# A change to a kernel

A Trainium2 kernel in raw Bass. Each change is traced through the code before it is run; then its result is given, and at the end why.

## The inputs

From the reference program:

~~~python
kernel_name = 'mk_conv_attn_hybrid_d2_conv_nchw512_r4_4478a4'
~~~

The reference program's inputs, by name, type and shape:

~~~text
x: float32 [2, 128, 16, 16]
L0_conv_log_A: float32 [16]
L0_conv_dt_w: float32 [16]
L0_conv_dt_b: float32 []
L0_conv_ln_w: float32 [16, 16]
L0_conv_ln_b: float32 [16, 16]
L1_attn_w_qkv: float32 [384, 128]
L1_attn_w_out: float32 [128, 128]
L1_attn_b_out: float32 [128]
~~~

## The kernel

This version passes the check below. Parts that the changes do not touch are left out, as marked.

~~~python
import math
from contextlib import ExitStack
import concourse.bass as bass
from concourse import mybir
F32 = mybir.dt.float32
F16 = mybir.dt.float16
BF16 = mybir.dt.bfloat16
U32 = mybir.dt.uint32
I32 = mybir.dt.int32
ALU = mybir.AluOpType
ACT = mybir.ActivationFunctionType
AX_X = mybir.AxisListType.X
P = 128
B, C, HW = 2, 128, 256
D = 16
HALVES = HW // P
NT = B * HALVES
ROWS = P // D
GROUP = C // 32
HEADS, HD = 8, 16
HG = 4
NG = B * HEADS // HG
VW = 32
EPS = 1e-5
FIELD = 1 << 16
DECAY = -math.log(0.9)
LO, OUT_LO, SHL, SHR = 16, 32, 39, 40
WIN = 4
LN_EXP_SET = 6
WARM_X, WARM_Z, WARM_SCAN, WARM_PV, WARM_OUT = 9, 1, 5, 8, 7
SHIFT_UNIT = 256.0
SHIFT_PAIR = 1.4451980835487744e+17
SP_CAP = 30.0
def conv_attn_ffn(nc, x, log_A, dt_w, dt_b, ln_w, ln_b, w_qkv, w_out, b_out, out):
    with ExitStack() as ctx:
        def sb(name, shape, dt=F32):
            return ctx.enter_context(nc.sbuf_tensor(name, shape, dt))
        def sem(name):
            return ctx.enter_context(nc.semaphore(name))
        x_sb = sb("x_sb", [P, B, HW])
        wqkv_sb = sb("wqkv_sb", [P, 3, P])
        wout_sb = sb("wout_sb", [P, P])
# ... lines 43 to 47 left out
        wT = sb("wT", [P, 3, P])
        woutT = sb("woutT", [P, 2, P])
        pcol = sb("pcol", [P, 5])
        dtw_blocks = sb("dtw_blocks", [P, ROWS])
# ... lines 52 to 57 left out
        ident = sb("ident", [P, P])
# ... lines 59 to 88 left out
        t1 = sb("t1", [P, NT, C])
        t1b = sb("t1b", [P, NT, C])
        tst = sb("tst", [P, NT, 6])
        tmv = sb("tmv", [P, NT, 2])
# ... lines 93 to 95 left out
        xtT = sb("xtT", [P, NT * P])
        parts = sb("parts", [P, NT, 2, HEADS, 4, HD], F16)
        stacks = sb("stacks", [P, 2, HEADS, NT * P], F16)
        qT, kT = stacks[:, 0, :, :], stacks[:, 1, :, :]
        v_aug = sb("v_aug", [P, NT, HEADS, VW])
        negmax = sb("negmax", [P, NG, HALVES, HG])
        mparts = sb("mparts", [P, NG, HALVES, HG, VW], F16)
        probs = sb("probs", [P, B * HEADS, HALVES, HW])
        pvq = sb("pvq", [P, NG, HW // VW, VW])
        rsum = sb("rsum", [P, NG, HW // VW])
        on = sb("on", [P, NG, HW // VW, VW])
        oT = sb("oT", [P, NG, HW])
        t2 = sb("t2", [P, NT, C])
        fst = sb("fst", [P, NT, 6])
        fmv = sb("fmv", [P, NT, 2])
        fln = sb("fln", [P, NT])
        frs = sb("frs", [P, NT])
        centred = sb("centred", [P, NT, SHR + 1])
        raised = sb("raised", [P, NT, SHR + 1])
        bar = sb("bar", [P, NT])
        one_frs = sb("one_frs", [P, NT])
        neg_frs = sb("neg_frs", [P, NT])
        neg_fm = sb("neg_fm", [P, NT])
        above = sb("above", [P, NT, SHR + 1])
        t3 = sb("t3", [P, NT, C])
        lift = sb("lift", [P, NT])
        turn = sb("turn", [P, NT])
# ... lines 123 to 138 left out
        ps = ctx.enter_context(nc.psum_tensor("ps", [P, 8, 512], F32))
        xhT_ps, aT_ps, y0T_ps = ps[:, 0:2, 0:HW], ps[:, 2:6:2, 0:HW], ps[:, 3:6:2, 0:HW]
        w_ps = ps[:, 6, :]
        g_ps = ps[:, 7, 0:6].rearrange("p (b k) -> p b k", k=3)
        pcol_ps = ps[:, 5, 0:5]
        xcT_ps = ps[:, 2:6:2, 0:HW]
        z_ps = [ps[:, 3, HW + D * b:HW + D * (b + 1)] for b in range(B)]
        kb_ps = ps[:, 5, HW:HW + D]
        xtT_ps = ps[:, 0:6:5, 0:HW]
        qkv_ps = ps[:, 2:6, :]
        stacks_ps = [ps[:, bank, :].bitcast(F16).rearrange("p (o a t) -> p o a t", o=2, a=2) for bank in (6, 7, 6, 6)]
        s1_ps = [ps[:, 0, :], ps[:, 1, :]]
        s2_ps = [ps[:, 2:4, :], ps[:, 4:6, :]]
        woutT_ps = ps[:, 7, 0:2 * P]
        mT_ps = ps[:, 7, 0:HW // 2].bitcast(F16)
        pv_ps = [ps[:, bank, 0:HW] for bank in (6, 6, 6, 7)]
        proj_ps = [ps[:, 0, 0:HW].rearrange("p (t c) -> p t c", c=C), ps[:, 0:2, HW:HW + C]]
        y_ps = [ps[:, 4, 0:HW].rearrange("p (t c) -> p t c", c=C), ps[:, 4:6, HW:HW + C]]
        s_x = sem("x_in")
        s_wqkv, s_wout, s_params, s_bc, s_bout = sem("wqkv_in"), sem("wout_in"), sem("params_in"), sem("bc_in"), sem("bout_in")
        s_ident, s_gavg, s_consts, s_pad = sem("ident"), sem("gavg"), sem("consts"), sem("pads")
        s_pool = sem("pool_step")
        s_dve = sem("dve_step")
        s_act = sem("act_step")
        s_gst, s_gps, s_rsin, s_rs = sem("gstats"), sem("gavg_done"), sem("rs_in"), sem("rs_ready")
        s_y0c, s_negmu, s_xcv, s_xca, s_y0 = sem("y0_coefs"), sem("negmu"), sem("xc_dve"), sem("xc_act"), sem("y0_ready")
        s_xcTp, s_xcT, s_diag, s_kb = sem("xcT_done"), [sem(f"xcT{b}_ready") for b in range(B)], sem("diag_ready"), sem("kb_done")
        s_ones, s_zr = sem("ones_ready"), sem("z_ready")
        s_xhT, s_y0T, s_pcolT, s_wTp = sem("xhT_done"), sem("y0T_done"), sem("pcolT_done"), sem("wT_done")
# ... lines 168 to 175 left out
        s_t1, s_tmv, s_trs, s_xt = sem("t1_ready"), sem("tvar_ready"), sem("trs_ready"), sem("xt_ready")
        s_xtTp, s_xtT, s_qkv = sem("xtT_done"), sem("xtT_ready"), sem("qkv_done")
        s_hi, s_v, s_lo = sem("hi_ready"), sem("v_ready"), sem("lo_ready")
        s_dup = sem("lo_copied")
        s_hi0, s_hi1 = sem("first_highs"), sem("second_highs")
        s_stacks, s_even, s_odd = sem("stacks_done"), sem("even_stacks"), sem("odd_stacks")
        s_even0, s_odd0 = sem("first_even_stacks"), sem("first_odd_stacks")
        s_s1, s_max, s_mp, s_mT = sem("s1_done"), sem("max_ready"), sem("mparts_ready"), sem("mT_done")
        s_mre, s_mro = sem("even_shifts"), sem("odd_shifts")
        s_s2, s_exp, s_pv, s_oT = sem("s2_done"), sem("exp_done"), sem("pv_done"), sem("oT_ready")
        s_pvq, s_rsum, s_on = sem("pvq_ready"), sem("rsum_ready"), sem("on_ready")
        s_wpad, s_wo, s_woT = sem("wout_padded"), sem("woutT_done"), sem("woutT_ready")
        s_proj, s_t2 = sem("proj_done"), sem("t2_ready")
        s_nfm, s_eqz = sem("t3_coefs"), sem("one_hots_zeroed")
        s_above, s_hot = sem("channels_tested"), sem("hot_fields_ready")
        s_t1b, s_fmv, s_frs = sem("t1b_ready"), sem("fvar_ready"), sem("frs_ready")
        s_t3, s_eq2 = sem("t3_ready"), sem("one_hots_ready")
        s_yT, s_y, s_out = sem("yT_done"), [sem(f"out{b}_ready") for b in range(B)], sem("out_done")
        block = ctx.enter_context(nc.Block())
        def twice(v):
            return v.rearrange("p (h d) -> p h d", d=HD).unsqueeze(2).broadcast_to([P, HEADS, 2, HD])
        def tiles(b):
            return range(HALVES * b, HALVES * (b + 1))
        def group_stacks(g, e):
            b, pair = g // 2, 2 * (g % 2)
            return stacks[:].rearrange("p o (a e) t -> p o a e t", e=2)[:, :, pair:pair + 2, e, HW * b:HW * (b + 1)]
        @block.sync
        def _(sp):
            xv = x.rearrange("b c h w -> c b (h w)")
            sp.dma_start(x_sb[:], xv).then_inc(s_x, 16)
            sp.dma_start(wqkv_sb[:], w_qkv.rearrange("(k p) h -> p k h", p=P)).then_inc(s_wqkv, 16)
            sp.dma_start(wout_sb[:], w_out).then_inc(s_wout, 16)
            yv = out.rearrange("b c h w -> c b (h w)")
            for b in range(B):
                sp.wait_ge(s_y[b], (1, HALVES)[b])
                sp.dma_start(yv[:, b, :], y_sb[:, b, :]).then_inc(s_out, 16)
            sp.wait_ge(s_out, 16 * B)
        @block.gpsimd
        def _(pool):
            given = {}
            def link(*many, s=s_pool):
                for ins in many:
                    given[s] = given.get(s, 0) + 1
                    ins.then_inc(s, 1)
                pool.wait_ge(s, given[s])
# ... lines 221 to 249 left out
            for e in range(2):
                free = slice(P // 2 * (1 - e), P // 2 * (2 - e))
                pool.wait_ge(s_kz, e + 1)
                if e == 0:
                    pool.wait_ge(s_xnv, HALVES)
                    pool.wait_ge(s_wmean, 1)
                    pool.tensor_tensor(wc[:], wqkv_sb[:], wmean[:].unsqueeze(2).broadcast_to([P, 3, P]), ALU.subtract)\
                        .then_inc(s_wc, 1)
                    pool.wait_ge(s_wc, 1)
                for a in range(2):
                    row = P // 2 * (1 - e) + VW * a
                    link(pool.memset(kv[row:row + 2, :, a, e, :].bitcast(F32), SHIFT_PAIR), s=s_pad)
                link(pool.memset(qT.rearrange("p (a e) t -> p a e t", e=2)[free, :, e, :].bitcast(F32), 0.0), s=s_pad)
            def second_lows(t):
                pool.wait_ge(s_lo, t + 1)
                low = parts[:, t, :, :, 3, :]
                slot = parts[:, t, 0, :, 2, :]
                both = bass.AP(slot.tensor, slot.offset, [slot.ap[0], [HEADS * 4 * HD - HD, 2], [4 * HD, HEADS], [1, HD]])
                pool.tensor_copy(both, low).then_inc(s_dup, 1)
            link(pool.memset(mparts[:].bitcast(F32), 0.0), s=s_pad)
            second_lows(0)
            second_lows(1)
            pool.wait_ge(s_trs, 2)
            for t in tiles(1):
                pool.tensor_scalar(xt[:, t, :], t1[:, t, :], tmv[:, t, 0:1], trs[:, t:t + 1],
                                   ALU.subtract, ALU.mult).then_inc(s_xt, 1)
            pool.wait_ge(s_dup, 2)
            pool.wait_ge(s_xt, 2)
            link(pool.memset(wout_pad[:], 0.0))
            pool.wait_ge(s_wout, 16)
            pool.tensor_copy(wout_pad[:].rearrange("p g j w -> p (g j) w")[:, :, 0:HD],
                             wout_sb[:].rearrange("p (h d) -> p h d", d=HD)).then_inc(s_wpad, 1)
            pool.wait_ge(s_wpad, 1)
            link(pool.iota(qmk[:], pattern=[[1, HW]], base=0, channel_multiplier=-1,
                           allow_small_or_imprecise_dtypes=True))
            link(pool.tensor_scalar(qmk[:], qmk[:], 0.0, 0.0, ALU.max, ALU.add), s=s_consts)
            link(pool.iota(iota_i[:], pattern=[[1, D]], base=0, channel_multiplier=0,
                      allow_small_or_imprecise_dtypes=True), s=s_consts)
            link(pool.iota(index_less_16[:], pattern=[[1, D]], base=-D, channel_multiplier=0,
                      allow_small_or_imprecise_dtypes=True), s=s_consts)
            for k in range(2):
                link(pool.tensor_scalar(hot_at[:, k, :], iota_i[:], float(FIELD << 4 * k), 2.0, ALU.mult, ALU.add),
                     s=s_consts)
                link(pool.memset(mask_at[:, k:k + 1], float((FIELD << 4 * k) * (D - 1) + 2)), s=s_consts)
            link(pool.memset(flip[:].bitcast(F32), 0.0), s=s_consts)
            link(pool.tensor_scalar(ident2[:], ident16[:], 2.0, 0.0, ALU.mult, ALU.add), s=s_consts)
            pool.memset(eq2[:], 0.0).then_inc(s_eqz, 1)
            second_lows(2)
            second_lows(3)
            pool.wait_ge(s_bout, 16)
            for b in range(B):
                pool.wait_ge(s_t1, b + 1)
                for t in tiles(b):
                    pool.tensor_tensor(t1b[:, t, :], t1[:, t, :], bout_bc[:], ALU.add).then_inc(s_t1b, 1)
            for g in range(NG - 1):
                pool.wait_ge(s_rsum, g + 1)
                pool.tensor_tensor(on[:, g, :, :], pvq[:, g, :, :],
                                   rsum[:, g, :].unsqueeze(2).broadcast_to([P, HW // VW, VW]), ALU.mult)\
                    .then_inc(s_on, 1)
            for b in range(B):
                ts = slice(HALVES * b, HALVES * (b + 1))
                if b == 1:
                    pool.wait_ge(s_rsum, NG)
                    pool.tensor_tensor(on[:, NG - 1, :, :], pvq[:, NG - 1, :, :],
                                       rsum[:, NG - 1, :].unsqueeze(2).broadcast_to([P, HW // VW, VW]), ALU.mult)\
                        .then_inc(s_on, 1)
                pool.wait_ge(s_frs, b + 1)
                link(pool.tensor_scalar(neg_frs[:, ts], frs[:, ts], -1.0, 0.0, ALU.mult, ALU.add),
                     pool.tensor_scalar(one_frs[:, ts], frs[:, ts], 1.0, 0.0, ALU.add, ALU.add))
                pool.tensor_tensor(neg_fm[:, ts], fmv[:, ts, 0], neg_frs[:, ts], ALU.mult).then_inc(s_nfm, 1)
                pool.wait_ge(s_above, b + 1)
                link(pool.tensor_scalar(lift[:, ts], above[:, ts, SHL], 0.5, 0.5, ALU.mult, ALU.add))
                pool.tensor_tensor(hot[:, ts, :, :], hot_at[:].unsqueeze(1).broadcast_to([P, HALVES, 2, D]),
# ... lines 323 to 325 left out
        def _(act):
# ... lines 327 to 332 left out
            act.dma_start(params[4:5, :].rearrange("p (r d) -> p r d", d=D),
                          dt_w.rearrange("(a r d) -> a r d", a=1, r=1).broadcast_to([1, ROWS, D]))\
               .then_inc(s_params, 16)
            act.dma_start(loga_bc[:], log_A.rearrange("(a d) -> a d", a=1).broadcast_to([P, D])).then_inc(s_bc, 16)
            act.dma_start(dtb_bc[:], dt_b.broadcast_to([P, 1])).then_inc(s_bc, 16)
            act.dma_start(bout_bc[:], b_out.rearrange("(a d) -> a d", a=1).broadcast_to([P, P])).then_inc(s_bout, 16)
            steps = [0]
            def link(ins):
                steps[0] += 1
                ins.then_inc(s_act, 1)
                act.wait_ge(s_act, steps[0])
            act.wait_ge(s_pcolT, 1)
            act.copy(pcol[:], pcol_ps).then_inc(s_pcol, 1)
            act.wait_ge(s_negmu, 1)
            act.activation(xc[:, 1, :], x_sb[:, 1, :], ACT.Identity, bias=negmu[:, 1:2]).then_inc(s_xca, 1)
            act.wait_ge(s_xcTp, 1)
            act.copy(xcT[:, 0, :], xcT_ps[:, 0, :]).then_inc(s_xcT[0], 1)
# ... lines 350 to 354 left out
            def y0_part(b):
                act.wait_ge(s_y0c, 2)
                act.activation(y0[:, b, :], x_sb[:, b, :], ACT.Identity, bias=neg_ms[:, b:b + 1],
                               scale=one_s[:, b:b + 1]).then_inc(s_y0, 1)
            y0_part(0)
            act.wait_ge(s_min, 1)
            link(act.activation(sp_exp[:], sp_min[:], ACT.Exp))
            act.activation(sp_ln[:], sp_exp[:], ACT.Ln, bias=1.0).then_inc(s_spl, 1)
            act.wait_ge(s_spa, 1)
            for b in range(B):
# ... lines 365 to 369 left out
            for h in range(HALVES):
                act.activation(xn[:, HALVES + h, :], xhT_ps[:, 1, P * h:P * (h + 1)], ACT.Identity,
                               bias=pcol[:, 2 + h:3 + h], scale=pcol[:, h:h + 1]).then_inc(s_xna, 1)
            act.wait_ge(s_wTp, 1)
            act.mul(wT[:, 0, :], w_ps[:, 0:P], 1.0 / (math.sqrt(HD) * DECAY)).then_inc(s_wT, 1)
            act.copy(wT[:, 1:3, :], w_ps[:, P:3 * P].rearrange("p (k h) -> p k h", k=2)).then_inc(s_wT, 1)
            def by_channel(b):
                act.wait_ge(s_xtTp, b + 1)
                act.copy(xtT[:, HW * b:HW * (b + 1)], xtT_ps[:, b, :]).then_inc(s_xtT, 1)
            def high_parts(t):
                act.wait_ge(s_qkv, t + 1)
                if t < HALVES:
                    act.activation(parts[:, t, :, :, 0, :].rearrange("p o h d -> p (o h) d"),
                                   qkv_ps[:, t, 0:2 * P].rearrange("p (g d) -> p g d", d=HD), ACT.Identity,
                                   scale=trs[:, t:t + 1]).then_inc(s_hi0, 1)
                    return
                act.copy(parts[:, t, 0, :, 0:2, :], twice(qkv_ps[:, t, 0:P])).then_inc(s_hi, 1)
                act.copy(parts[:, t, 1, :, 0:4:2, :], twice(qkv_ps[:, t, P:2 * P])).then_inc(s_hi, 1)
            def second_highs(t):
                act.wait_ge(s_hi0, t + 1)
                slot = parts[:, t, 0, :, 1, :]
                both = bass.AP(slot.tensor, slot.offset, [slot.ap[0], [HEADS * 4 * HD + HD, 2], [4 * HD, HEADS], [1, HD]])
                act.copy(both, parts[:, t, :, :, 0, :]).then_inc(s_hi1, 1)
# ... lines 393 to 404 left out
            def v_part(t):
                act.wait_ge(s_lo, t + 1)
                if t == 0:
                    act.wait_ge(s_pad, 1)
                values = qkv_ps[:, t, 2 * P:3 * P].rearrange("p (h d) -> p h d", d=HD)
                if t < HALVES:
                    act.activation(v_aug[:, t, :, 0:HD], values, ACT.Identity, scale=trs[:, t:t + 1]).then_inc(s_v, 1)
                else:
                    act.copy(v_aug[:, t, :, 0:HD], values).then_inc(s_v, 1)
            def even_stacks(g):
                act.wait_ge(s_stacks, g + 1)
                if g == 0:
                    for a in range(2):
                        act.copy(group_stacks(g, 0)[0:P // 2, :, a, :], stacks_ps[g][0:P // 2, :, a, :])\
                           .then_inc(s_even0, 1)
                    return
                act.copy(group_stacks(g, 0)[0:P // 2], stacks_ps[g][0:P // 2]).then_inc(s_even, 1)
            def even_shifts(g):
                act.wait_ge(s_mT, g + 1)
                act.copy(qT.rearrange("p (a e) t -> p a e t", e=2)[P // 2:P, 2 * (g % 2):2 * (g % 2) + 2, 0,
                                                                      HW * (g // 2):HW * (g // 2 + 1)],
                         mT_ps[P // 2:P, :].unsqueeze(1).broadcast_to([P // 2, 2, HW])).then_inc(s_mre, 1)
            def token_scale(b):
                act.wait_ge(s_fmv, 2 * b + 2)
                link(act.activation(fln[:, 2 * b:2 * b + 2], fmv[:, 2 * b:2 * b + 2, 1], ACT.Ln, bias=EPS))
                act.activation(frs[:, 2 * b:2 * b + 2], fln[:, 2 * b:2 * b + 2], ACT.Exp, scale=-0.5)\
                   .then_inc(s_frs, 1)
            def plus_normalised(b):
                act.wait_ge(s_nfm, b + 1)
                for t in tiles(b):
                    act.activation(t3[:, t, :], t2[:, t, :], ACT.Identity, bias=neg_fm[:, t:t + 1],
                                   scale=one_frs[:, t:t + 1]).then_inc(s_t3, 1)
            def exponentials(c):
                act.wait_ge(s_s2, c + 1)
                act.activation(probs[:, 2 * c:2 * c + 2, :, :].rearrange("p h k q -> p (h k q)"),
                               s2_ps[c % 2].rearrange("p a n -> p (a n)"), ACT.Exp, scale=DECAY)\
                   .then_inc(s_exp, 1)
            even_stacks(0)
            by_channel(1)
            even_stacks(1)
            high_parts(2)
            v_part(0)
            v_part(1)
            high_parts(3)
            act.wait_ge(s_wo, 1)
            act.copy(woutT[:].rearrange("p g c -> p (g c)"), woutT_ps).then_inc(s_woT, 1)
            v_part(2)
            v_part(3)
# ... lines 453 to 471 left out
        def _(dve):
            steps = [0]
            def link(*many):
                for ins in many:
                    steps[0] += 1
                    ins.then_inc(s_dve, 1)
                dve.wait_ge(s_dve, steps[0])
            dve.memset(warm[:], 0.0).then_inc(s_warm, 1)
            for e in range(2):
# ... lines 481 to 485 left out
            link(*[dve.bn_aggr(cmv[:, b, 0:2], cst[:, b, :]) for b in range(B)])
            dve.tensor_scalar(negmu[:], cmv[:, :, 0], -1.0, None, ALU.mult).then_inc(s_negmu, 1)
            for b in range(B):
                dve.scalar_tensor_tensor(cmv[:, b, 2:3], cmv[:, b, 0:1], cmv[:, b, 0:1], cmv[:, b, 1:2],
                                         ALU.mult, ALU.add).then_inc(s_gst, 1)
            dve.tensor_scalar(xc[:, 0, :], x_sb[:, 0, :], cmv[:, 0, 0:1], None, ALU.subtract).then_inc(s_xcv, 1)
            dve.wait_ge(s_gps, 1)
            link(dve.tensor_copy(gmv[:], g_ps))
# ... lines 494 to 500 left out
            dve.wait_ge(s_rs, 1)
            dve.tensor_scalar(one_s[:], rs[:, 0, :], 1.0, None, ALU.add).then_inc(s_y0c, 1)
            dve.scalar_tensor_tensor(neg_ms[:], gmv[:, :, 0], -1.0, rs[:, 0, :], ALU.mult, ALU.mult)\
               .then_inc(s_y0c, 1)
# ... lines 505 to 511 left out
            dve.wait_ge(s_zr, B)
            dve.tensor_scalar(sp_min[:], sp_z[:], SP_CAP, None, ALU.min).then_inc(s_min, 1)
            dve.wait_ge(s_wqkv, 16)
            link(dve.tensor_reduce(wsum[:], wqkv_sb[:], AX_X, ALU.add))
            dve.tensor_scalar(wmean[:], wsum[:], 1.0 / P, None, ALU.mult).then_inc(s_wmean, 1)
            def norm_channels(h):
                dve.wait_ge(s_pcol, 1)
                dve.wait_ge(s_xhT, 1)
                dve.tensor_scalar(xn[:, h, :], xhT_ps[:, 0, P * h:P * (h + 1)], pcol[:, h:h + 1], pcol[:, 2 + h:3 + h],
                                  ALU.mult, ALU.add).then_inc(s_xnv, 1)
            norm_channels(0)
            dve.wait_ge(s_spl, 1)
# ... lines 524 to 528 left out
            def scan(b):
                dve.wait_ge(s_aT, b + 1)
                dve.wait_ge(s_xna if b else s_xnv, 2)
                for t in tiles(b):
                    dve.tensor_tensor_scan(hs[:, t, :], aT_ps[:, b, P * (t % 2):P * (t % 2 + 1)], xn[:, t, :], 0.0,
                                           ALU.mult, ALU.add).then_inc(s_scan, 1)
            def add_y0(b):
                dve.wait_ge(s_y0T, b + 1)
                dve.wait_ge(s_scan, 2 * b + 2)
                dve.tensor_tensor(t1[:, 2 * b:2 * b + 2, :], y0T_ps[:, b, :].rearrange("p (t c) -> p t c", c=C),
                                  hs[:, 2 * b:2 * b + 2, :], ALU.add).then_inc(s_t1, 1)
                dve.wait_ge(s_t1, b + 1)
                for t in tiles(b):
                    dve.bn_stats(tst[:, t, :], t1[:, t, :]).then_inc(s_tst, 1)
            def aggregate(b):
                for t in tiles(b):
                    dve.wait_ge(s_tst, t + 1)
                    dve.bn_aggr(tmv[:, t, :], tst[:, t, :]).then_inc(s_tmv, 1)
# ... lines 547 to 552 left out
            def low_parts(t):
                if t < HALVES:
                    dve.wait_ge(s_hi0, t + 1)
                    dve.wait_ge(s_trs, 1)
                    dve.scalar_tensor_tensor(parts[:, t, :, :, 3, :].rearrange("p o h d -> p (o h) d"),
                                             qkv_ps[:, t, 0:2 * P].rearrange("p (g d) -> p g d", d=HD),
                                             trs[:, t:t + 1],
                                             parts[:, t, :, :, 0, :].rearrange("p o h d -> p (o h) d"),
                                             ALU.mult, ALU.subtract).then_inc(s_lo, 1)
                    return
                dve.wait_ge(s_hi, 2 * (t - HALVES) + 2)
                dve.tensor_tensor(parts[:, t, :, :, 3, :],
                                  qkv_ps[:, t, 0:2 * P].rearrange("p (o h d) -> p o h d", o=2, d=HD),
                                  parts[:, t, :, :, 0, :], ALU.subtract).then_inc(s_lo, 1)
            def odd_stacks(g):
                dve.wait_ge(s_stacks, g + 1)
                if g == 0:
                    for a in range(2):
                        dve.tensor_copy(group_stacks(g, 1)[P // 2:P, :, a, :], stacks_ps[g][P // 2:P, :, a, :])\
                           .then_inc(s_odd0, 1)
                    return
                dve.tensor_copy(group_stacks(g, 1)[P // 2:P], stacks_ps[g][P // 2:P]).then_inc(s_odd, 1)
            def odd_shifts(g):
                dve.wait_ge(s_mT, g + 1)
                dve.tensor_copy(qT.rearrange("p (a e) t -> p a e t", e=2)[0:P // 2, 2 * (g % 2):2 * (g % 2) + 2, 1,
                                                                             HW * (g // 2):HW * (g // 2 + 1)],
                                mT_ps[0:P // 2, :].unsqueeze(1).broadcast_to([P // 2, 2, HW])).then_inc(s_mro, 1)
            def by_query(g):
                dve.wait_ge(s_pv, g + 1)
                dve.transpose(pvq[:, g, :, :].rearrange("p a w -> p (a w)"), pv_ps[g]).then_inc(s_pvq, 1)
            def invert(g):
                dve.wait_ge(s_pvq, g + 1)
                dve.reciprocal(rsum[:, g, :], pvq[:, g, :, HD]).then_inc(s_rsum, 1)
            def by_dim(g):
                dve.wait_ge(s_on, g + 1)
                dve.transpose(oT[:, g, :], on[:, g, :, :].rearrange("p a w -> p (a w)")).then_inc(s_oT, 1)
            def residual(b):
                dve.wait_ge(s_proj, b + 1)
                dve.wait_ge(s_t1b, 2 * b + 2)
                dve.tensor_tensor(t2[:, 2 * b:2 * b + 2, :], proj_ps[b],
                                  t1b[:, 2 * b:2 * b + 2, :], ALU.add).then_inc(s_t2, 1)
            def token_stats(b):
                dve.wait_ge(s_t2, b + 1)
                link(*[dve.bn_stats(fst[:, t, :], t2[:, t, :]) for t in tiles(b)])
                for t in tiles(b):
                    dve.bn_aggr(fmv[:, t, :], fst[:, t, :]).then_inc(s_fmv, 1)
            def find_channels(b):
                ts = slice(HALVES * b, HALVES * (b + 1))
                dve.wait_ge(s_fmv, 2 * b + 2)
                link(dve.tensor_tensor(centred[:, ts, :], t2[:, ts, 0:SHR + 1],
                                       fmv[:, ts, 0].unsqueeze(2).broadcast_to([P, HALVES, SHR + 1]), ALU.subtract),
                     dve.tensor_scalar(bar[:, ts], fmv[:, ts, 1], EPS, 0.25, ALU.add, ALU.mult))
                link(dve.scalar_tensor_tensor(raised[:, ts, :], centred[:, ts, :], 0.0, centred[:, ts, :],
                                              ALU.max, ALU.mult))
                dve.tensor_tensor(above[:, ts, :], raised[:, ts, :],
                                  bar[:, ts].unsqueeze(2).broadcast_to([P, HALVES, SHR + 1]), ALU.is_gt)\
                   .then_inc(s_above, 1)
                dve.wait_ge(s_above, b + 1)
                one = above[:, ts, LO:LO + D]
                windows = bass.AP(one.tensor, one.offset, [one.ap[0], one.ap[1], [WIN, 3], [1, D]])
                link(dve.tensor_tensor(cand[:, ts, :, :], windows,
                                       index_less_16[:].unsqueeze(1).unsqueeze(1).broadcast_to([P, HALVES, 3, D]),
                                       ALU.mult),
                     dve.tensor_scalar(flip[:, ts, 2], above[:, ts, SHL], 15.0, None, ALU.add),
                     dve.scalar_tensor_tensor(turn[:, ts], above[:, ts, SHR], 0.5, above[:, ts, SHL], ALU.mult, ALU.max))
                link(dve.tensor_reduce(first[:, ts, :], cand[:, ts, :, :], AX_X, ALU.min),
                     dve.tensor_tensor(active[:, ts], turn[:, ts], above[:, ts, 0], ALU.mult))
            def look_up(b):
                ts = slice(HALVES * b, HALVES * (b + 1))
                link(dve.scalar_tensor_tensor(idx[:, ts, :], first[:, ts, :].bitcast(U32), 15, flip[:, ts, :],
                                              ALU.bitwise_and, ALU.bitwise_xor),
                     dve.tensor_tensor(mask[:, ts, :], mask_at[:].unsqueeze(1).broadcast_to([P, HALVES, 2]),
                                       active[:, ts].unsqueeze(2).broadcast_to([P, HALVES, 2]), ALU.mult))
                link(dve.scalar_tensor_tensor(val[:, ts], idx[:, ts, 1], 16.0, idx[:, ts, 0], ALU.mult, ALU.add))
                link(dve.tensor_tensor(shifted[:, ts], val[:, ts], idx[:, ts, 2], ALU.logical_shift_left))
            def one_hots(b):
                ts = slice(HALVES * b, HALVES * (b + 1))
                link(dve.scalar_tensor_tensor(field[:, ts, :], shifted[:, ts].unsqueeze(2).broadcast_to([P, HALVES, 2]), 3,
                                              mask[:, ts, :], ALU.bitwise_or, ALU.bitwise_and))
                dve.wait_ge(s_eqz, 1)
                dve.wait_ge(s_hot, b + 1)
                dve.tensor_tensor(eq2[:, ts, :, 0:D], hot[:, ts, :, :],
                                  field[:, ts, :].unsqueeze(3).broadcast_to([P, HALVES, 2, D]), ALU.is_equal)\
                   .then_inc(s_eq2, 1)
            def largest(h):
                g = h // HG
                quadrant = 2 * (1 - h % 2) + h % HG // 2
                dve.wait_ge(s_s1, h + 1)
                dve.tensor_reduce(negmax[:, g, :, quadrant], s1_ps[h % 2].rearrange("p (q k) -> p q k", q=HALVES),
                                  AX_X, ALU.max, negate=True).then_inc(s_max, 1)
                if h % HG == HG - 1:
                    dve.wait_ge(s_max, h + 1)
                    if g == 0:
                        dve.wait_ge(s_pad, 8)
                    halves = [mparts[:, g, :, :, i] for i in range(2)]
                    link(dve.tensor_scalar(halves[0], negmax[:, g, :, :], 1 / SHIFT_UNIT, None, ALU.mult))
                    dve.scalar_tensor_tensor(halves[1], negmax[:, g, :, :], 1 / SHIFT_UNIT, halves[0],
                                             ALU.mult, ALU.subtract).then_inc(s_mp, 1)
            low_parts(0)
            low_parts(1)
# ... lines 653 to 671 left out
            largest(10)
            invert(0)
            largest(11)
            largest(12)
            by_dim(0)
            odd_shifts(2)
            largest(13)
            by_query(1)
            invert(1)
            largest(14)
            by_dim(1)
            largest(15)
            residual(0)
            odd_shifts(3)
            token_stats(0)
            by_query(2)
            invert(2)
            dve.wait_ge(s_consts, 9)
            find_channels(0)
            by_dim(2)
            look_up(0)
            by_query(3)
            invert(3)
            by_dim(3)
            one_hots(0)
            residual(1)
            token_stats(1)
            find_channels(1)
            look_up(1)
            one_hots(1)
            dve.wait_ge(s_yT, NT)
            dve.tensor_copy(y_sb[:, 1, P:HW], y_ps[1][:, 1, :]).then_inc(s_y[1], 1)
        @block.tensor
        def _(pe):
            def keep_warm(n, bank=0):
                for _ in range(n):
                    pe.matmul(ps[:, bank, :], warm[:, 0:P], warm[:], start=True, stop=True)
            pe.wait_ge(s_warm, 1)
            keep_warm(WARM_X)
            pe.wait_ge(s_ident, 1)
            pe.wait_ge(s_params, 48)
            pe.transpose(pcol_ps, params[:], ident[0:5, 0:5]).then_inc(s_pcolT, 1)
            pe.wait_ge(s_gavg, 2)
            pe.wait_ge(s_gst, B)
            pe.matmul(g_ps, group_avg[:], cmv[:], start=True, stop=True).then_inc(s_gps, 1)
            for b, s_xc in enumerate((s_xcv, s_xca)):
                pe.wait_ge(s_xc, 1)
# ... lines 719 to 724 left out
            pe.matmul(kb_ps, ones[:], wdb[:, HALVES:2 * HALVES, :].rearrange("p h r -> p (h r)"),
                      start=True, stop=True).then_inc(s_kb, 1)
            for b in range(B):
                pe.wait_ge(s_xcT[b], 1)
# ... lines 729 to 738 left out
            def y0_by_token(b):
                pe.wait_ge(s_zr, B)
                pe.wait_ge(s_pcol, 1)
                pe.wait_ge(s_y0, b + 1)
                for h in range(HALVES):
                    last = pe.transpose(y0T_ps[:, b, P * h:P * (h + 1)], y0[:, b, P * h:P * (h + 1)],
                                        ident[:])
                last.then_inc(s_y0T, 1)
            def decays_by_token(b):
                pe.wait_ge(s_dec, b + 1)
                for h in range(HALVES):
                    last = pe.transpose(aT_ps[:, b, P * h:P * (h + 1)],
                                        decay[:, b, ROWS * h:ROWS * (h + 1), :].rearrange("p r c -> p (r c)"), ident[:])
                last.then_inc(s_aT, 1)
# ... lines 753 to 763 left out
            def by_channel(b):
                if b == 0:
                    pe.wait_ge(s_t1, 1)
                for t in tiles(b):
                    if b == 1:
                        pe.wait_ge(s_xt, t % 2 + 1)
                    last = pe.transpose(xtT_ps[:, b, P * (t % 2):P * (t % 2 + 1)], (t1, xt)[b][:, t, :], ident[:])
                last.then_inc(s_xtTp, 1)
            def qkv(t):
                b = t // HALVES
                pe.wait_ge(s_wT, 2)
                pe.wait_ge(s_t1, b + 1)
                pe.wait_ge(s_xtT, b + 1)
                pe.matmul(qkv_ps[:, t, 0:3 * P], xtT[:, P * t:P * (t + 1)],
                          wT[:, 0:3, :].rearrange("p k h -> p (k h)"), start=True, stop=True).then_inc(s_qkv, 1)
            by_channel(0)
            keep_warm(2, 7)
# ... lines 781 to 784 left out
            def transpose_stacks(g):
# ... lines 786 to 788 left out
                if g >= 2:
                    pe.wait_ge(s_even0 if g == 2 else s_even, 2)
                    pe.wait_ge(s_odd0 if g == 2 else s_odd, 2)
                for o in range(2):
                    for a in range(2):
# ... lines 794 to 799 left out
            def transpose_wout():
                pe.wait_ge(s_wpad, 1)
                pe.wait_ge(s_even, 1)
                pe.wait_ge(s_odd, 1)
                for g in range(2):
                    last = pe.transpose(woutT_ps[:, P * g:P * (g + 1)],
                                        wout_pad[:, g, :, :].rearrange("p j w -> p (j w)"), ident[:])
                last.then_inc(s_wo, 1)
            def scores_by_query(h):
                b, e = h // HEADS, h % HEADS
                if h < HG:
                    pe.wait_ge(s_even0, h // 2 + 1)
                    pe.wait_ge(s_odd0, h // 2 + 1)
                else:
                    pe.wait_ge(s_even, h // HG)
                    pe.wait_ge(s_odd, h // HG)
                if h == 0:
                    pe.wait_ge(s_pad, 7)
                if h >= 2:
                    pe.wait_ge(s_max, h - 1)
                for t in range(HALVES):
                    last = pe.matmul(s1_ps[h % 2][:, HW * t:HW * (t + 1)],
                                     qT[:, e, HW * b + P * t:HW * b + P * (t + 1)],
                                     kT[:, e, HW * b:HW * (b + 1)], start=True, stop=True)
                last.then_inc(s_s1, 1)
            def shift_rows(g):
                pe.wait_ge(s_mp, g + 1)
                if g == 0:
                    pe.wait_ge(s_woT, 1)
                else:
                    pe.wait_ge(s_mre, g)
                    pe.wait_ge(s_mro, g)
                for t in range(HALVES):
                    last = pe.transpose(mT_ps[:, P * t:P * (t + 1)],
                                        mparts[:, g, t, :, :].rearrange("p h w -> p (h w)"), ident16[:])
                last.then_inc(s_mT, 1)
            def scores_by_key(h):
                c, b, e = h // 2, h // HEADS, h % HEADS
                pe.wait_ge(s_mre if h % 2 == 0 else s_mro, h // HG + 1)
                if h % 2 == 0:
                    if c >= 2:
                        pe.wait_ge(s_exp, c - 1)
                    else:
                        pe.wait_ge(s_lo, HALVES * (c + 1))
                        pe.wait_ge(s_v, HALVES * (c + 1))
                        pe.wait_ge(s_consts, 2)
                for t in range(HALVES):
                    dst = s2_ps[c % 2][:, h % 2, HW * t:HW * (t + 1)]
                    pe.matmul(dst, kT[:, e, HW * b + P * t:HW * b + P * (t + 1)], qT[:, e, HW * b:HW * (b + 1)],
                              start=True, stop=False)
                    last = pe.matmul(dst[:, P * t:HW], ident16[:], qmk[:, 0:HW - P * t], start=False, stop=True)
                if h % 2 == 1:
                    last.then_inc(s_s2, 1)
            def values(g, t):
                b = g // 2
                if g == NG - 1:
                    pe.wait_ge(s_mre, NG)
                    pe.wait_ge(s_mro, NG)
                elif g > 0:
                    pe.wait_ge(s_pvq, g)
                else:
                    pe.wait_ge(s_odd, NG - 1)
                    pe.wait_ge(s_even, NG - 1)
                pe.wait_ge(s_exp, 2 * g + 2)
                for j in range(HG):
                    last = pe.matmul(pv_ps[g][VW * j:VW * (j + 1), :],
                                     v_aug[:, 2 * b + t, HG * (g % 2) + j, :], probs[:, HG * g + j, t, :],
                                     start=(t == 0), stop=(t == HALVES - 1))
                if t == HALVES - 1:
                    last.then_inc(s_pv, 1)
            def project(b):
                if b == 0:
                    pe.wait_ge(s_max, B * HEADS - 1)
                    steps = [(t, g) for t in range(HALVES) for g in range(2)]
                else:
                    pe.wait_ge(s_max, B * HEADS)
                    pe.wait_ge(s_t2, 1)
                    steps = [(t, g) for g in range(2) for t in range(HALVES)]
                for t, g in steps:
                    pe.wait_ge(s_oT, 2 * b + g + 1)
                    last = pe.matmul(proj_ps[b][:, t, :], oT[:, 2 * b + g, P * t:P * (t + 1)], woutT[:, g, :],
                                     start=(g == 0), stop=(g == 1))
                last.then_inc(s_proj, 1)
            def output(b):
                if b == 0:
                    pe.wait_ge(s_exp, B * HEADS // 2)
                else:
                    pe.wait_ge(s_y[0], 1)
                def plain(t):
                    pe.wait_ge(s_t3, 2 * b + t + 1)
                    pe.matmul(y_ps[b][:, t, :], t3[:, 2 * b + t, :], ident[:], start=True, stop=False,
                              skip_group_check=True)
                def marked(t):
                    pe.wait_ge(s_consts, 10)
                    pe.wait_ge(s_eq2, b + 1)
                    flat = eq2[:, 2 * b + t, :, :].rearrange("p k w -> p (k w)")
                    for k in range(2):
                        last = pe.matmul(y_ps[b][OUT_LO:OUT_LO + VW, t, :], flat[:, VW * k:VW * (k + 1)], ident2[:],
                                         start=False, stop=(k == 1), skip_group_check=True)
                    last.then_inc(s_yT, 1)
                if b == 0:
                    for t in range(HALVES):
                        plain(t)
                        marked(t)
                else:
                    for t in range(HALVES):
                        plain(t)
                    for t in range(HALVES):
                        marked(t)
# ... lines 909 to 928 left out
            scores_by_key(3)
            for g in range(2, NG):
                scores_by_query(HG * g)
                shift_rows(g - 1)
                scores_by_query(HG * g + 1)
                values(g - 2, 0)
                values(g - 2, 1)
                scores_by_query(HG * g + 2)
                scores_by_key(HG * g - 4)
                scores_by_key(HG * g - 3)
                scores_by_query(HG * g + 3)
                scores_by_key(HG * g - 2)
                scores_by_key(HG * g - 1)
            project(0)
            shift_rows(3)
            values(2, 0)
            values(2, 1)
            for h in range(HG * (NG - 1), HG * NG):
                scores_by_key(h)
            values(3, 0)
            values(3, 1)
            keep_warm(WARM_PV, 2)
            project(1)
            output(0)
            keep_warm(WARM_OUT, 2)
            output(1)
_INS = ["x", "L0_conv_log_A", "L0_conv_dt_w", "L0_conv_dt_b", "L0_conv_ln_w", "L0_conv_ln_b",
        "L1_attn_w_qkv", "L1_attn_w_out", "L1_attn_b_out"]
_OUTS = [((2, 128, 16, 16), "float32")]
def kernel(**inputs):
    import numpy as _np
    import concourse.bacc as _bacc
    from concourse import mybir as _mybir
    from concourse.bass_utils import run_bass_kernel_spmd as _run
    nc = _bacc.Bacc("TRN2", target_bir_lowering=False, num_devices=1)
    arrays, args = {}, []
    for name in _INS:
# ... lines 966 to 969 left out
        args.append(nc.dram_tensor(f"in_{name}_dram", a.shape, _mybir.dt.from_np(a.dtype), kind="ExternalInput").ap())
    for i, (shape, dtype) in enumerate(_OUTS):
        dt = _mybir.dt.from_np(_np.dtype(dtype))
        args.append(nc.dram_tensor(f"out_{i}_dram", shape, dt, kind="ExternalOutput").ap())
# ... lines 974 to 977 left out
~~~

## The check

Each version is built for the chip and then run in the instruction-level simulator with its race detector on. The run must end, and the outputs must be finite and agree with the reference within bounds. A version can fail by a data race, a semaphore race, a deadlock, NaN or inf, wrong values, a read of memory that it has not written, or a refusal by the build. The simulator fills memory that was never written with NaN and refuses most reads of bytes that still belong to an earlier tile.

## Change 1, to the kernel above

~~~diff
--- before.py
+++ after.py
@@ -27,7 +27,7 @@
 LO, OUT_LO, SHL, SHR = 16, 32, 39, 40
 WIN = 4
 LN_EXP_SET = 6
-WARM_X, WARM_Z, WARM_SCAN, WARM_PV, WARM_OUT = 9, 1, 5, 8, 7
+WARM_X, WARM_Z, WARM_SCAN, WARM_PV, WARM_OUT = 9, 1, 5, 5, 7
 SHIFT_UNIT = 256.0
 SHIFT_PAIR = 1.4451980835487744e+17
 SP_CAP = 30.0
@@ -105,7 +105,6 @@
         rsum = sb("rsum", [P, NG, HW // VW])
         on = sb("on", [P, NG, HW // VW, VW])
         oT = sb("oT", [P, NG, HW])
-        t2 = sb("t2", [P, NT, C])
         fst = sb("fst", [P, NT, 6])
         fmv = sb("fmv", [P, NT, 2])
         fln = sb("fln", [P, NT])
@@ -152,7 +151,7 @@
         woutT_ps = ps[:, 7, 0:2 * P]
         mT_ps = ps[:, 7, 0:HW // 2].bitcast(F16)
         pv_ps = [ps[:, bank, 0:HW] for bank in (6, 6, 6, 7)]
-        proj_ps = [ps[:, 0, 0:HW].rearrange("p (t c) -> p t c", c=C), ps[:, 0:2, HW:HW + C]]
+        proj_ps = [ps[:, 0, 0:HW].rearrange("p (t c) -> p t c", c=C), ps[:, 1:7:5, HW:HW + C]]
         y_ps = [ps[:, 4, 0:HW].rearrange("p (t c) -> p t c", c=C), ps[:, 4:6, HW:HW + C]]
         s_x = sem("x_in")
         s_wqkv, s_wout, s_params, s_bc, s_bout = sem("wqkv_in"), sem("wout_in"), sem("params_in"), sem("bc_in"), sem("bout_in")
@@ -185,9 +184,10 @@
         s_s2, s_exp, s_pv, s_oT = sem("s2_done"), sem("exp_done"), sem("pv_done"), sem("oT_ready")
         s_pvq, s_rsum, s_on = sem("pvq_ready"), sem("rsum_ready"), sem("on_ready")
         s_wpad, s_wo, s_woT = sem("wout_padded"), sem("woutT_done"), sem("woutT_ready")
-        s_proj, s_t2 = sem("proj_done"), sem("t2_ready")
+        s_proj = sem("proj_done")
         s_nfm, s_eqz = sem("t3_coefs"), sem("one_hots_zeroed")
         s_above, s_hot = sem("channels_tested"), sem("hot_fields_ready")
+        s_fst = sem("last_fstats")
         s_t1b, s_fmv, s_frs = sem("t1b_ready"), sem("fvar_ready"), sem("frs_ready")
         s_t3, s_eq2 = sem("t3_ready"), sem("one_hots_ready")
         s_yT, s_y, s_out = sem("yT_done"), [sem(f"out{b}_ready") for b in range(B)], sem("out_done")
@@ -266,7 +266,6 @@
                 slot = parts[:, t, 0, :, 2, :]
                 both = bass.AP(slot.tensor, slot.offset, [slot.ap[0], [HEADS * 4 * HD - HD, 2], [4 * HD, HEADS], [1, HD]])
                 pool.tensor_copy(both, low).then_inc(s_dup, 1)
-            link(pool.memset(mparts[:].bitcast(F32), 0.0), s=s_pad)
             second_lows(0)
             second_lows(1)
             pool.wait_ge(s_trs, 2)
@@ -279,6 +278,7 @@
             pool.wait_ge(s_wout, 16)
             pool.tensor_copy(wout_pad[:].rearrange("p g j w -> p (g j) w")[:, :, 0:HD],
                              wout_sb[:].rearrange("p (h d) -> p h d", d=HD)).then_inc(s_wpad, 1)
+            link(pool.memset(mparts[:].bitcast(F32), 0.0), s=s_pad)
             pool.wait_ge(s_wpad, 1)
             link(pool.iota(qmk[:], pattern=[[1, HW]], base=0, channel_multiplier=-1,
                            allow_small_or_imprecise_dtypes=True))
@@ -287,6 +287,8 @@
                       allow_small_or_imprecise_dtypes=True), s=s_consts)
             link(pool.iota(index_less_16[:], pattern=[[1, D]], base=-D, channel_multiplier=0,
                       allow_small_or_imprecise_dtypes=True), s=s_consts)
+            second_lows(2)
+            second_lows(3)
             for k in range(2):
                 link(pool.tensor_scalar(hot_at[:, k, :], iota_i[:], float(FIELD << 4 * k), 2.0, ALU.mult, ALU.add),
                      s=s_consts)
@@ -294,8 +296,6 @@
             link(pool.memset(flip[:].bitcast(F32), 0.0), s=s_consts)
             link(pool.tensor_scalar(ident2[:], ident16[:], 2.0, 0.0, ALU.mult, ALU.add), s=s_consts)
             pool.memset(eq2[:], 0.0).then_inc(s_eqz, 1)
-            second_lows(2)
-            second_lows(3)
             pool.wait_ge(s_bout, 16)
             for b in range(B):
                 pool.wait_ge(s_t1, b + 1)
@@ -432,7 +432,7 @@
             def plus_normalised(b):
                 act.wait_ge(s_nfm, b + 1)
                 for t in tiles(b):
-                    act.activation(t3[:, t, :], t2[:, t, :], ACT.Identity, bias=neg_fm[:, t:t + 1],
+                    act.activation(t3[:, t, :], proj_ps[b][:, t % HALVES, :], ACT.Identity, bias=neg_fm[:, t:t + 1],
                                    scale=one_frs[:, t:t + 1]).then_inc(s_t3, 1)
             def exponentials(c):
                 act.wait_ge(s_s2, c + 1)
@@ -586,20 +586,22 @@
             def by_dim(g):
                 dve.wait_ge(s_on, g + 1)
                 dve.transpose(oT[:, g, :], on[:, g, :, :].rearrange("p a w -> p (a w)")).then_inc(s_oT, 1)
-            def residual(b):
-                dve.wait_ge(s_proj, b + 1)
-                dve.wait_ge(s_t1b, 2 * b + 2)
-                dve.tensor_tensor(t2[:, 2 * b:2 * b + 2, :], proj_ps[b],
-                                  t1b[:, 2 * b:2 * b + 2, :], ALU.add).then_inc(s_t2, 1)
             def token_stats(b):
-                dve.wait_ge(s_t2, b + 1)
-                link(*[dve.bn_stats(fst[:, t, :], t2[:, t, :]) for t in tiles(b)])
+                if b == 0:
+                    dve.wait_ge(s_proj, 1)
+                    link(*[dve.bn_stats(fst[:, t, :], proj_ps[0][:, t, :]) for t in tiles(b)])
+                else:
+                    for t in tiles(1):
+                        dve.wait_ge(s_proj, t)
+                        dve.bn_stats(fst[:, t, :], proj_ps[1][:, t - HALVES, :]).then_inc(s_fst, 1)
                 for t in tiles(b):
+                    if b == 1:
+                        dve.wait_ge(s_fst, t - 1)
                     dve.bn_aggr(fmv[:, t, :], fst[:, t, :]).then_inc(s_fmv, 1)
             def find_channels(b):
                 ts = slice(HALVES * b, HALVES * (b + 1))
                 dve.wait_ge(s_fmv, 2 * b + 2)
-                link(dve.tensor_tensor(centred[:, ts, :], t2[:, ts, 0:SHR + 1],
+                link(dve.tensor_tensor(centred[:, ts, :], proj_ps[b][:, :, 0:SHR + 1],
                                        fmv[:, ts, 0].unsqueeze(2).broadcast_to([P, HALVES, SHR + 1]), ALU.subtract),
                      dve.tensor_scalar(bar[:, ts], fmv[:, ts, 1], EPS, 0.25, ALU.add, ALU.mult))
                 link(dve.scalar_tensor_tensor(raised[:, ts, :], centred[:, ts, :], 0.0, centred[:, ts, :],
@@ -681,7 +683,6 @@
             largest(14)
             by_dim(1)
             largest(15)
-            residual(0)
             odd_shifts(3)
             token_stats(0)
             by_query(2)
@@ -694,7 +695,6 @@
             invert(3)
             by_dim(3)
             one_hots(0)
-            residual(1)
             token_stats(1)
             find_channels(1)
             look_up(1)
@@ -867,19 +867,29 @@
                                      start=(t == 0), stop=(t == HALVES - 1))
                 if t == HALVES - 1:
                     last.then_inc(s_pv, 1)
-            def project(b):
-                if b == 0:
-                    pe.wait_ge(s_max, B * HEADS - 1)
-                    steps = [(t, g) for t in range(HALVES) for g in range(2)]
-                else:
-                    pe.wait_ge(s_max, B * HEADS)
-                    pe.wait_ge(s_t2, 1)
-                    steps = [(t, g) for g in range(2) for t in range(HALVES)]
-                for t, g in steps:
-                    pe.wait_ge(s_oT, 2 * b + g + 1)
-                    last = pe.matmul(proj_ps[b][:, t, :], oT[:, 2 * b + g, P * t:P * (t + 1)], woutT[:, g, :],
-                                     start=(g == 0), stop=(g == 1))
+            def add_residual(b, t):
+                pe.wait_ge(s_t1b, 2 * b + t + 1)
+                pe.matmul(proj_ps[b][:, t, :], ident[:], t1b[:, 2 * b + t, :], start=True, stop=False,
+                          skip_group_check=True)
+            def project(b, t, g):
+                pe.wait_ge(s_oT, 2 * b + g + 1)
+                return pe.matmul(proj_ps[b][:, t, :], oT[:, 2 * b + g, P * t:P * (t + 1)], woutT[:, g, :],
+                                 start=False, stop=(g == 1), skip_group_check=True)
+            def project_first():
+                pe.wait_ge(s_max, B * HEADS - 1)
+                for t in range(HALVES):
+                    add_residual(0, t)
+                    for g in range(2):
+                        last = project(0, t, g)
                 last.then_inc(s_proj, 1)
+            def project_last(g):
+                pe.wait_ge(s_max, B * HEADS)
+                for t in range(HALVES):
+                    if g == 0:
+                        add_residual(1, t)
+                    last = project(1, t, g)
+                    if g == 1:
+                        last.then_inc(s_proj, 1)
             def output(b):
                 if b == 0:
                     pe.wait_ge(s_exp, B * HEADS // 2)
@@ -939,7 +949,7 @@
                 scores_by_query(HG * g + 3)
                 scores_by_key(HG * g - 2)
                 scores_by_key(HG * g - 1)
-            project(0)
+            project_first()
             shift_rows(3)
             values(2, 0)
             values(2, 1)
@@ -947,8 +957,9 @@
                 scores_by_key(h)
             values(3, 0)
             values(3, 1)
+            project_last(0)
             keep_warm(WARM_PV, 2)
-            project(1)
+            project_last(1)
             output(0)
             keep_warm(WARM_OUT, 2)
             output(1)
~~~

### Trace

1. Hunks in order.
 - `WARM_PV` goes from 8 to 5.
 - SBUF `t2` and semaphore `s_t2` go; `s_fst` is new.
 - `proj_ps[1]` moves from banks 0,1 to `1:7:5`, which is banks 1 and 6, columns 256:384.
 - The Pool memset of `mparts` (on `s_pad`) moves below the `wout_pad` copy.
 - `second_lows(2)` and `second_lows(3)` move above the `hot_at` constants.
 - ACT `plus_normalised` now reads `proj_ps[b]` in PSUM.
 - DVE `residual` goes, and `token_stats` and `find_channels` read `proj_ps[b]`.
 - PE adds `t1b` by an identity matmul. `project` splits into `project_first`, `project_last(0)` and `project_last(1)`, with `s_proj` reaching 3.

2. Does the warm count matter? `keep_warm(WARM_PV, 2)` writes bank 2 only. The preceding `values(3, 0)` waits `s_exp` at 8, so every exponential has finished reading `s2_ps`. Five writes or eight leave the same state.

3. Does the moved memset keep its counts? The two trips of the `e` loop give 3 + 3 increments of `s_pad`. With the constants 7 (PE) and 8 (`largest`), one earlier increment is implied, matching `act.wait_ge(s_pad, 1)`. `mparts` remains the eighth, so `dve.wait_ge(s_pad, 8)` at `largest(3)` still covers it.
 The memset now sits behind `s_trs` 2, `s_dup` 2, `s_xt` 2 and `s_wout` 16. Those concern the second batch's statistics, tiles 0 and 1, and a DMA. The DVE order around `largest(0..3)` is left out, so a cycle is neither shown nor hinted at; none is assumed.

4. Can the earlier `second_lows(2)` starve something? Before it Pool has issued qmk, iota_i and index_less_16. With one hidden increment `s_consts` is 4, so PE's wait for 2 in `scores_by_key` is met. The total is 1+3+4+1+1 = 10, matching waits 9 (flip) and 10 (ident2). `s_lo` 3 and 4 need `high_parts(2)` and `high_parts(3)`, which use none of the later Pool constants. No printed cycle exists.

5. Is the accumulation in bank 0 sound? `project_first` runs t=0: residual with `start=True`, then g=0 and g=1 with `start=False`. Then t=1 does the same in columns 128:256. The second start clears the bits of bank 0, but tile 0 is already complete and only its bits are lost. `proj_ps[0]` is read after `s_proj` 1. The last user of bank 0 is `largest(14)`, whose increment is the fifteenth, and PE waits `s_max` 15.

6. Is the accumulation in banks 1 and 6 sound? `project_last(0)` waits `s_max` 16, so `largest(15)` has left bank 1. It starts tile 0 in bank 1, then waits `s_oT` 3 in `project(1, 0, 0)`. Only then does `add_residual(1, 1)` write bank 6. `s_oT` 3 follows `by_dim(2)`, which follows `s_on` 3, `s_rsum` 3 and `s_pvq` 3, so `by_query(2)` has finished reading bank 6. `values(3)` uses bank 7. The two open groups sit in different banks, and the warm matmuls clear only bank 2. The g=1 matmuls therefore add onto set bits.

7. Do the new counts agree? `s_proj` is 1 after the first batch, 2 after tile (1,0), 3 after tile (1,1). `token_stats(1)` waits `s_proj` 2 for t=2 and 3 for t=3. `s_fst` waits are 1 and 2. While DVE reads bank 1 for t=2, PE writes bank 6. Both `bn_aggr` inputs are waited for. `s_t1b` waits are 1,2,3,4, each covering its tile in Pool order.

8. Are the operands legal? `bn_stats` and the `centred` `tensor_tensor` take one PSUM input each, the other being SBUF. ACT may read PSUM. The identity matmul multiplies fp32 `ident` by fp32 `t1b` with 128 output columns. `ident.T @ t1b` gives `t1b` in [token, channel] layout, which matches the attention projection. Values should agree.

9. Who still needs `t2`? The printed readers were `plus_normalised`, `token_stats` and `find_channels`, all converted. The removed `s_t2` wait in `project(1)` protected the reuse of bank 0 by the old layout. The new layout does not reuse it. Later PE writes touch banks 2, 4 and 5 only, so no write hits a tile still being read.

10. What orders the two readers of a projected tile? ACT reads `proj_ps[0][:, t % HALVES, :]` (bank 0, all partitions) after `act.wait_ge(s_nfm, 1)`. DVE reads `proj_ps[b][:, :, 0:SHR + 1]` in `find_channels(0)` (bank 0, all partitions) after `dve.wait_ge(s_fmv, 2)`.
 `s_nfm` comes from Pool after `s_frs`, which ACT raises after `s_fmv` 2. That chain orders ACT behind `token_stats`, but not behind `centred`. Pool waits `s_above` only after it has raised `s_nfm`. DVE waits for no `s_t3` before `centred`. Between `token_stats(0)` and `find_channels(0)` DVE also sits in `by_query(2)` waiting `s_pv` 3, and then on `s_consts`, so its read can slide late. ACT's call order is left out.

11. Does that pair matter, both being reads? The Trainium skill's PSUM page says any two engines on one bank and quadrant collide, ScalarE read with VectorE read included, with wrong data as a result. Formerly both engines read `t2` in SBUF, where this was harmless. The printed code elsewhere keeps such readers apart: `v_part` waits `s_lo` although it needs no low part, and even and odd stacks split at partition 64. The same gap exists for b=1 in banks 1 and 6: `centred` follows `s_fmv` 4 at once, while ACT passes through Ln, Exp and two Pool steps. There the gap in time is large, but still only timing.

12. Weighing. The sums, counts, bank reuse and operands hold. The one opening is the unordered ACT and DVE reads of bank 0 (and of banks 1 and 6). No byte is written there meanwhile, so whether the detector objects depends on its counting read against read as a bank conflict. The skill's rule does count it, and no printed wait closes it. The forecast is a PSUM bank conflict between `plus_normalised` and `find_channels`, with a pass as the near alternative.

Verdict before the run: it fails with a data race (chance of passing: 46 in 100).

### Result

The version failed with a data race.

~~~text
PsumBankConflict: PSUM bank conflict (core 0): Activation READ(ps) and the earlier DVE READ(ps) both use PSUM bank 0, partitions 0-31, and nothing orders them: the earlier instruction is DVE instruction #94 and engine Activation is only synchronized with DVE instructions through #93.
Prior Instruction I-498 : DVE TensorTensor wait:S[fvar_ready]>=2 out=[dt.float32@centred_set:[[164, 128], [1, 82]]] in=[dt.float32@ps_set:[[4096, 128], [128, 2], [1, 41]], dt.float32@fmv_set:[[8, 128], [2, 2], [0, 41]]] op=AluOpType.subtract  update:S[dve_step]++1
Current Instruction I-302 : ACT Activation wait:S[t3_coefs]>=1 out=[dt.float32@t3_set:[[512, 128], [1, 128]]] in=[dt.float32@ps_set:[[4096, 128], [1, 128]], dt.float32@neg_fm_set:[[4, 128], [1, 1]], dt.float32@one_frs_set:[[4, 128], [1, 1]], 0] func=ActivationFunctionType.Identity  update:S[t3_ready]++1
~~~

## Trying a fix

Step 10 found this fault: DVE I-498, instruction #94, is the `centred` subtraction of `find_channels(0)`; Activation I-302 is `plus_normalised(0)`, synchronized only through #93. A repair needs Activation to wait for `s_above`, raised after `centred` is read. The shared helper also cures `b=1`.

~~~diff
--- before.py
+++ after.py
@@ -432,4 +432,5 @@
             def plus_normalised(b):
                 act.wait_ge(s_nfm, b + 1)
+                act.wait_ge(s_above, b + 1)
                 for t in tiles(b):
                     act.activation(t3[:, t, :], proj_ps[b][:, t % HALVES, :], ACT.Identity, bias=neg_fm[:, t:t + 1],
~~~

`link` completes `centred` before `raised` and `above`, so `s_above` at `b + 1` orders both batches' readers. The risk is a cycle through Activation's left-out order. The message shows `centred` running before the activation, and `find_channels` waits for nothing from other engines after it, so a cycle is unlikely. Counts are unchanged, since Pool already waits for the same values. A later fault in values or in banks 1 and 6 could still show, but a pass is favoured. Chance of passing: 88 in 100.

The patched version passed the check.

The run confirms that `act.wait_ge(s_above, b + 1)` clears the reported bank 0 conflict and that Activation's left-out call order, on which the forecast could only call a cycle unlikely, makes no deadlock; the patched version was not run on a chip. It cures the fault and keeps the change, giving up only the overlap of `plus_normalised` with `centred`, `bar`, `raised` and `above`. Of these, only `centred` must be awaited.

## Why change 1 failed

The rule that decides the case is in the Trainium skill's PSUM page: two engines on one bank and quadrant collide, ScalarE read with VectorE read included. Before the change both engines read `t2` in SBUF, where two reads needed no order. If the reads overlap on a chip, the page reports PSUM_COLLISION and mostly wrong data, so the harm is real (not run).

The trace in hindsight. The real cause was reached. Step 10 decided it by following `s_nfm` back to `s_fmv`; step 11 supplied the read-against-read rule.

One supporting reason in step 10 is false: the waits in `by_query(2)` and on `s_consts` cannot let `centred` slide behind ACT's read. Pool waits `s_rsum` 3, which follows `by_query(2)`, and raises `s_consts` to 9, both before it issues `neg_fm`, so both waits are met before ACT passes `s_nfm` 1. The missing order after them is what remains. Step 8 also gives `bn_stats` a second input in SBUF. The call has one input, so its operands are legal all the same. The counts hold. Recounted: `s_pad` 1+3+3+1 = 8, `s_consts` 1+3+4+1+1 = 10, `s_oT` 3 implying `s_pvq` 3.

The result settles step 12's doubt: the checker does count two reads as a bank conflict. The b=1 pair named in step 11 was not reported, as the run stopped at bank 0; the patched version orders it with the same `s_above` wait, and its pass shows no second fault behind the first.

Steps 3 and 4 rested partly on left-out lines, with one hidden increment inferred for each semaphore. Step 10 noted that ACT's call order was left out.

To carry over. When a change makes two engines read a PSUM result directly instead of an SBUF copy, check that a semaphore orders every pair of their reads in the same bank and quadrant, even though neither writes. Trace the later reader's wait back to see exactly which instruction of the other engine it covers.
